# A change to a kernel

A Trainium2 kernel in Tile. Each change is traced through the code before it is run; then its result is given, and at the end why.

## The inputs

From the reference program:

~~~python
kernel_name = 'mk_conv_seq_d2_conv_nchw384_70bf76'
~~~

The reference program's inputs, by name, type and shape:

~~~text
x: float32 [8, 384, 32, 32]
L0_conv_w_qkv: float32 [1152, 384]
L0_conv_b_qkv: float32 [1152]
L0_conv_w_proj: float32 [384, 384]
L0_conv_b_proj: float32 [384]
L0_conv_g1: float32 [384]
L0_conv_beta1: float32 [384]
L0_conv_g2: float32 [384]
L0_conv_beta2: float32 [384]
L0_conv_w_fc1: float32 [1536, 384]
L0_conv_b_fc1: float32 [1536]
L0_conv_w_fc2: float32 [384, 1536]
L0_conv_b_fc2: float32 [384]
L1_conv_dw_w: float32 [384, 1, 7, 7]
L1_conv_dw_b: float32 [384]
L1_conv_ln_w: float32 [384]
L1_conv_ln_b: float32 [384]
L1_conv_w1: float32 [384, 1536]
L1_conv_b1: float32 [1536]
L1_conv_grn_gamma: float32 [1536]
L1_conv_grn_beta: float32 [1536]
L1_conv_w2: float32 [1536, 384]
L1_conv_b2: float32 [384]
~~~

## The kernel

This version passes the check below. Parts that the changes do not touch are left out, as marked.

~~~python
import heapq
from contextlib import ExitStack
import concourse.bass as bass
import concourse.tile as tile
from concourse import mybir
from concourse._compat import with_exitstack
from concourse.masks import make_identity
F32 = mybir.dt.float32
AF = mybir.ActivationFunctionType
ALU = mybir.AluOpType
AX = mybir.AxisListType
P = 128
B, C, H, W = 8, 384, 32, 32
N = H * W
CT = C // P
HEADS, HD = 8, 48
NP = HEADS // 2
HID = 4 * C
HT = HID // P
KS, PAD = 7, 3
HP, WP = H + 2 * PAD, W + 2 * PAD
NH = N // 2
KT = N // P
VW = HD + 1
# ... lines 25 to 30 stand in the diff
SUM_LOW, SUM_HIGH = 1e-25, 1e25
FORMS = (
    "-a11-a12+a31",
    "+a21+a22+a31+a32",
    "-a21-a22+a33",
    "a32",
    "+a21+a22+a31",
    "-a11-a12-a33",
    "+a11+a12",
    "+a22-a23-a33",
    "+a11+a12+a13-a23-a33",
    "+a12+a21+a31",
    "a33",
    "-a12+a23+a33",
    "-a12",
    "-a12+a13-a33",
    "-a23-a33",
# ... lines 48 to 53 left out
_WIDTHS = [
    ("bqk", 2 * CT), ("bv", NP), ("bproj", CT), ("g1", CT), ("beta1", CT), ("g2", CT), ("beta2", CT),
    ("bfc1", HT), ("bfc2", CT), ("dww", CT * KS * KS), ("dwb", CT), ("lnw", CT), ("lnb", CT),
    ("b1", HT), ("gamma", HT), ("gbeta", HT), ("b2", CT),
]
VEC, _n = {}, 0
for _name, _w in _WIDTHS:
    VEC[_name] = (_n, _w)
    _n += _w
NVEC = _n
class Flow:
    def __init__(self):
        self.now, self.n, self.due, self.inside = 0.0, 0, [], False
    def pe(self, us):
        self.now += us
        if self.inside:
            return
        self.inside = True
        while self.due and self.due[0][0] <= self.now:
            at, _, chain, paced = heapq.heappop(self.due)
            self._step(chain, at, paced)
        self.inside = False
    def _step(self, chain, at, paced):
        wait = next(chain, None)
        if wait is not None:
            self.n += 1
            heapq.heappush(self.due, ((at if paced else self.now) + wait, self.n, chain, paced))
    def spawn(self, chain, paced=False):
        self._step(chain, self.now, paced)
        return chain
    def finish(self, chain):
        if chain is None:
            return
        self.due = [d for d in self.due if d[2] is not chain]
        heapq.heapify(self.due)
        inside, self.inside = self.inside, True
        for _ in chain:
            pass
        self.inside = inside
@with_exitstack
def block_kernel(
# ... lines 95 to 101 left out
    wfc1: bass.AP,
# ... lines 103 to 106 left out
):
    nc = tc.nc
    PSUM = bass.MemoryType.PSUM
    const = ctx.enter_context(tc.tile_pool(name="const", bufs=1))
    one = ctx.enter_context(tc.tile_pool(name="one", bufs=1))
    two = ctx.enter_context(tc.tile_pool(name="two", bufs=2))
    three = ctx.enter_context(tc.tile_pool(name="three", bufs=3))
    ring = ctx.enter_context(tc.tile_pool(name="ring", bufs=9))
    small = ctx.enter_context(tc.tile_pool(name="small", bufs=4))
    dram = ctx.enter_context(tc.tile_pool(name="dram", bufs=4, space=bass.MemoryType.DRAM))
    ps_s = ctx.enter_context(tc.tile_pool(name="ps_s", bufs=2, space=PSUM))
    ps_o = ctx.enter_context(tc.tile_pool(name="ps_o", bufs=4, space=PSUM))
# ... lines 119 to 124 stand in the diff
    def half(h):
        return slice(h * NH, (h + 1) * NH)
    def image_of(t, b):
        return t[b] if isinstance(b, int) else t[bass.ds(b, 1)].rearrange("o c n -> (o c) n")
    def load_x(b, tag, parts=2, engine=nc.sync):
        xt = one.tile([P, CT, N], F32, tag=tag, name=f"{tag}_{b}")
        src = image_of(x, b).rearrange("(c p) n -> p c n", p=P)
        for i in range(parts):
            cols = slice(i * N // parts, (i + 1) * N // parts)
            engine.dma_start(out=xt[:, :, cols], in_=src[:, :, cols])
        return xt
# ... lines 136 to 144 left out
    pad = const.tile([P, CT, HP, WP], F32, name="pad")
    v = const.tile([P, KT, HEADS * VW + 64 - VW], F32, name="v")
    attn = const.tile([P, NP, NH], F32, name="attn")
# ... lines 148 to 152 left out
    bfc1 = const.tile([P, HT], F32, name="bfc1_f")
    b1 = const.tile([P, HT], F32, name="b1_f")
    b2 = const.tile([P, CT], F32, name="b2_f")
    def col(name, i):
        at, width = VEC[name]
        assert i < width
        return vec[:, at + i : at + i + 1]
    def inner(ct):
        return pad[:, ct, PAD : PAD + H, PAD : PAD + W]
    def image(ap):
        return ap.rearrange("p (h w) -> p h w", h=H)
    def o_tile(name):
        return ps_o.tile([P, NH], F32, tag="o", name=name)
    def weighted(dst, part, name, k):
        if k == 0:
            nc.vector.tensor_scalar(dst, part, col(name, 0), None, ALU.mult)
        else:
            nc.vector.scalar_tensor_tensor(dst, part, col(name, k), dst, ALU.mult, ALU.add)
    def column_sums(ps, i, weights, rows=slice(0, P)):
        nc.tensor.matmul(out=ps[rows, i : i + 1], lhsT=weights, rhs=ones[:, 0:1], start=True, stop=True)
        flow.pe(0.2)
    def columns(name):
        at, width = VEC[name]
        return vec[:, at : at + width]
    class Weights:
        def __init__(self, plan, held=None):
            self.todo = list(plan)
# ... lines 180 to 188 left out
        def load(self):
            if self.todo and self.todo[0][0][0] == self.held:
                self.owed += 1
            elif self.todo:
                key, source = self.todo.pop(0)
                t = ring.tile([P, 6 * P], F32, tag="w", name="_".join(str(k) for k in key))
                if source is not None:
                    nc.sync.dma_start(out=t[:, : source.shape[1]], in_=source)
                self.tiles[key] = t.rearrange("p (k o) -> p k o", o=P)
        def at(self, *key):
            return self.tiles[key]
        def used(self, *key):
            del self.tiles[key]
            self.load()
    def chunk(w, c):
        return w[:, c * 6 * P : (c + 1) * 6 * P]
# ... lines 205 to 210 stand in the diff
        at = ((m - 1) * HT + 4 * (k - 1)) * P
        return w[:, at : at + 4 * P]
    def plan_thirds(name, w, sums):
        plan = []
        for i, form in enumerate(FORMS):
            plain = form[0] == "a"
            plan.append(((name, i), block_of(w, int(form[1]), int(form[2])) if plain else sums[:, i, :]))
        return plan
    def plan_fc2_fast(tag):
        return plan_thirds(f"fc2_{tag}", wfc2, s_fc2)
    def plan_qk(tag):
        return [((f"qk_{tag}", m), s_qk[:, m, :]) for m in range(CT)]
    def plan_w1(tag, fast=True):
        plan = []
        for i in range(NC):
            plan.append(((f"w1_{tag}", i, "A"), chunk(w1, i)))
            if fast:
                plan.append(((f"w1_{tag}", i, "S"), s_w1[:, i, :, :].rearrange("p j o -> p (j o)")))
        return plan
    def plan_w2(tag, fast=True):
        if fast:
            return plan_thirds(f"w2_{tag}", w2, s_w2)
        return [((f"w2_{tag}", a), chunk(w2, c)) for c, a in enumerate(RAW)]
    def linear(lhsT, rhs, nk, name):
        ps = ps_s.tile([P, N], F32, tag="s", name=name)
        for k in range(nk):
            for h in range(2):
                nc.tensor.matmul(
                    out=ps[:, half(h)],
                    lhsT=lhsT(k),
                    rhs=rhs(k)[:, half(h)],
# ... lines 242 to 244 left out
            flow.pe(2 * U)
        return ps
    def linear_half(lhsT, rhs, nk, h, name):
        ps = o_tile(name)
# ... lines 249 to 261 left out
    def other_table(dst, src, function, **kw):
        nc.scalar.activation(dst, src, function, **kw)
        table[0] = None
    def token_sums(t, name, fold, wait):
# ... lines 266 to 271 left out
        rows = [slice(0, 64), slice(64, P)]
        parts = [(fold, slice(0, width))]
        if fold == "columns":
            parts = [(j, slice(j * width // 2, (j + 1) * width // 2)) for j in range(2)]
        for j, cols in parts:
# ... lines 277 to 279 left out
        for j, cols in parts:
# ... lines 281 to 286 left out
    def layernorm(src, dst, h, eps, g, name, switch, spare=None, spaced=False, slow=1.0, fold=None, wait=3.4, gentle=False):
        cols = h if isinstance(h, slice) else half(h)
# ... lines 289 to 301 left out
        totals = yield from token_sums(a, f"{name}_sum{h}", fold, wait)
        yield 0.8
        for ct in range(CT):
# ... lines 305 to 312 left out
        for ct in range(CT):
# ... lines 314 to 322 left out
        totals = yield from token_sums(squares[0], f"{name}_var{h}", fold, wait)
# ... lines 324 to 332 left out
        for ct in range(CT):
# ... lines 334 to 339 left out
        tiles = [three.tile([P, 2, NH], F32, tag="p", name=f"{name}_{i}") for i in range(2)]
        return [t[:, j, :] for t in tiles for j in range(2)]
    def abreast(*args, places=averages, fold=True, wait=3.4, gentle=False, factor=1.4):
# ... lines 343 to 347 left out
        while chains:
            waits = []
            for chain in list(chains):
                wait = next(chain, None)
                if wait is None:
                    chains.remove(chain)
                else:
                    waits.append(wait)
# ... lines 356 to 365 left out
    def qk(b, xn, weights=None):
        big = one.tile([P, HT * N], F32, tag="big", name=f"qk_{b}")
        parts = big[:, : 2 * NP * N].rearrange("p (i m n) -> p i m n", i=2, m=NP)
        moves = [(own, other) for i in range(2) for own, other in pieces(lambda m: parts[:, i, m, :])]
        def finish(i, m, src, cols=slice(0, N)):
            at = i * CT + m
            bias = bqk[:, at : at + 1]
            nc.scalar.activation(parts[:, i, m, cols], src, AF.Identity, bias=bias, scale=1.0 if i else SCALE)
# ... lines 374 to 387 left out
        def plain(i, m):
            finish(i, m, linear(*args(i, m), f"qk_{b}_{i * CT + m}"))
            move(i, m)
        def fast(m):
            b11, b12, b21, b22, b31, b32 = (xn[:, s, half(n)] for s in range(CT) for n in range(2))
            t1, t2, t3, t4 = (attn[:, i, :] for i in range(4))
            a11, a12, a13, _, a22, a23 = (wqk_sb[:, k, i * CT + m, :] for i in range(2) for k in range(CT))
            sums = weights.at(f"qk_{b}", m)
            s1, s2, s3, s4 = (sums[:, k, :] for k in range(4))
            c11, c12, c21, c22 = (parts[:, i, m, half(n)] for i in range(2) for n in range(2))
# ... lines 398 to 401 left out
            def product(*pairs):
                bank = o_tile(f"qk_{b}_{m}")
                accumulate(bank, list(pairs))
                return bank
            def plus(dst, bank, part):
# ... lines 407 to 438 left out
    def values(b, xn, tiles=range(KT)):
# ... lines 440 to 452 left out
        for ct in range(CT):
# ... lines 454 to 466 left out
    def average(b, qh, m, outs, sums, backs):
# ... lines 468 to 472 left out
        at = (qh * NP + m) * 8
        part = sums[:, at : at + 8]
        rows = attn[HD : HD + 65 : 64, m, :]
# ... lines 476 to 498 left out
    def attention(b, xt, qT, kT, last_tile, ready, first):
        sums = two.tile([P, 2 * NP * 8], F32, tag="sums", name=f"sums_{b}")
        outs, chains, ps, backs = {}, {}, {}, ({}, {})
# ... lines 502 to 517 left out
        def product(qh, m, t, p):
            if t == 0:
                for i in range(2):
                    outs[i] = o_tile(f"o_{b}_{qh}_{m}_{i}")
            for i in range(2):
                keys = slice(64 * i, 64 * i + 64)
                for j in range(2):
                    at = (2 * m + j) * VW
                    nc.tensor.matmul(
                        out=outs[i][64 * j : 64 * j + 64, :],
                        lhsT=v[keys, t, at : at + 64],
                        rhs=p[keys, j, :],
                        start=(t == 0),
                        stop=(t == KT - 1),
                    )
            flow.pe(U)
            if t == KT - 1:
                chains[qh, m] = flow.spawn(average(b, qh, m, dict(outs), sums, backs[qh]))
        steps = [(qh, m, t) for qh in range(2) for m in ORDER for t in range(KT)]
        ln_table()
        ln = None
        for n in range(len(steps) + 2):
# ... lines 540 to 549 left out
            if n - 2 == len(steps) // 2 + 6:
                for chain in first:
                    flow.finish(chain)
                xn = one.tile([P, CT, N], F32, tag="xn", name=f"xn2_{b}")
# ... lines 554 to 558 left out
                ln = layernorm(xt, xn, 0, eps0, "g2", f"ln2_{b}", False, spaced=True, slow=slow, fold="columns", wait=4.5)
                ln = flow.spawn(ln)
# ... lines 561 to 570 left out
    def exact_attention(xt, qT, kT):
        nc.vector.memset(attn, 0.0)
        for qt in range(N // P):
            for m in range(NP):
                for j in range(2):
                    q0 = qt * P
                    head = 2 * m + j
                    rows = slice(64 * j, 64 * j + HD)
# ... lines 579 to 586 left out
                    p = three.tile([P, N], F32, tag="p", name=f"xp_{tag}")
                    rsum = small.tile([P, 1], F32, tag="rsum", name=f"xrsum_{tag}")
                    nc.scalar.activation(p, s, AF.Exp, bias=nmax, accum_out=rsum)
                    nc.vector.reciprocal(rsum, rsum)
                    nc.vector.tensor_scalar(p, p, rsum, None, ALU.mult)
                    pT = three.tile([P, KT, P], F32, tag="p", name=f"xpT_{tag}")
                    for g in range(2):
# ... lines 594 to 597 left out
                        nc.scalar.copy(pT[:, 4 * g : 4 * g + 4, :], ps)
                    o = o_tile(f"xo_{tag}")
                    orow = slice(64 * j, 64 * j + HD)
# ... lines 601 to 608 left out
                    nc.vector.tensor_copy(attn[orow, m, q0 % NH : q0 % NH + P], o[orow, :P])
            if (qt + 1) * P % NH == 0:
                for own, other in pieces(lambda k: attn[:, k, :]):
                    nc.sync.dma_start(out=other, in_=own)
                proj("x", xt, qt * P // NH)
    def gelu_half(hid, m, h, xn, weights, wname, name):
        w = weights.at(wname, m // CM)[:, m % CM * CT : (m % CM + 1) * CT, :]
        ps = linear_half(lambda k: w[:, k, :], lambda k: xn[:, k, :], CT, h, f"{name}_{h}_{m}")
        other_table(hid[:, m, half(h)], ps, AF.Gelu, bias=bfc1[:, m : m + 1])
    def difference(dst, more, less):
        nc.scalar.mul(dst, less, -1.0)
        nc.gpsimd.dma_start(out=dst, in_=more, accum_op=ALU.add)
    def pad_half(xt, r, n):
        rows = slice(n * H // 2, (n + 1) * H // 2)
        nc.scalar.copy(inner(r)[:, rows, :], xt[:, r, half(n)].rearrange("p (h w) -> p h w", w=W))
# ... lines 624 to 633 stand in the diff
            if m == 3 and rest:
# ... lines 635 to 649 stand in the diff
        by_thirds(xt, hid, e, True, weights, f"fc2_{tag}", bias, lambda r, n: pad_half(xt, r, n), f"fc2_{b}")
    def by_thirds(xt, hid, e, made, weights, wname, column, done, name):
        b11, b12, b21, b22, b31, b32 = (
            [hid[:, 4 * k + 2 * i : 4 * k + 2 * i + 2, half(n)] for i in range(2)] for k in range(3) for n in range(2)
        )
        c11, c12, c21, c22, c31, c32 = (xt[:, r, half(n)] for r in range(CT) for n in range(2))
        spare = three.tile([P, 2, NH], F32, tag="p", name=f"{name}_spare")
        count = iter(range(len(FORMS)))
        def product(pairs):
            n = next(count)
            if n % 2:
                bank = ps_s.tile([P, 2, NH], F32, tag="s", name=f"{name}_p{n}")[:, 0, :]
            else:
                bank = o_tile(f"{name}_p{n}")
            w = weights.at(wname, n)
            accumulate(bank, [(w[:, k, :], pairs[k // 2][:, k % 2, :]) for k in range(4)])
            weights.used(wname, n)
            return bank
        def copy(dst, bank):
            nc.scalar.copy(dst, bank)
            return dst
        def temporary(key):
            return two.tile([P, NH], F32, tag="r", name=f"{name}_{key}")
        def bias(r, dst, part):
            nc.vector.scalar_tensor_tensor(dst, part, column(r), dst, ALU.add, ALU.add)
        def op(dst, x, y, which=ALU.add):
            nc.vector.tensor_tensor(dst, x, y, which)
        def both_pairs(dst, x, y, which=ALU.add):
            for i in range(2):
                op(dst[i], x[i], y[i], which)
                yield 1.6
        def adding(dst, src):
            for i in range(2):
                nc.gpsimd.dma_start(out=dst[i], in_=src[i], accum_op=ALU.add)
        making_e = None if made else flow.spawn(both_pairs(e, b11, b12, ALU.subtract), paced=True)
        n16 = copy(spare[:, 0, :], product(b12))
        bias(2, c31, product(b21))
# ... lines 687 to 698 left out
        n17 = copy(spare[:, 1, :], product(f))
# ... lines 700 to 729 left out
        op(c12, p, c12)
        op(c11, n18, c11)
        op(n17, n18, n17)
        op(c22, n17, c22)
        done(1, 1)
        bias(1, c21, n17)
        op(c12, product(b32), c12)
        done(0, 1)
        flow.finish(making_d)
        p = product(d)
        op(c11, p, c11)
        done(0, 0)
        op(c21, p, c21)
        done(1, 0)
    def mlp_by_halves(b, xt, xn, weights, ln, rest, between):
        hid = one.tile([P, HT * N], F32, tag="big", name=f"hid_{b}").rearrange("p (m n) -> p m n", m=HT)
        for h in range(2):
            wa, wb = f"fc1_{b}_{h}", f"fc2_{b}_{h}"
            flow.finish(ln)
            for m in range(HT):
                gelu_half(hid, m, h, xn, weights, wa, f"fc1_{b}")
                if m % CM == CM - 1:
                    weights.used(wa, m // CM)
                if m == 5 and h == 0:
                    rest()
                    ln = flow.spawn(layernorm(xt, xn, 1, eps0, "g2", f"ln2_{b}", True, slow=2.0))
                if m == HT - 1 and h == 0:
                    between(0, -1, ln)
            for ct in range(CT):
                keys = RAW[2 * ct : 2 * ct + 2]
                tiles = [weights.at(wb, key)[:, k, :] for key in keys for k in range(6)]
                ps = linear_half(lambda k: tiles[k], lambda k: hid[:, k, :], HT, h, f"fc2_{b}_{ct}_{h}")
                for key in keys:
                    weights.used(wb, key)
                add_first(xt, ct, h, ps)
                pad_half(xt, ct, h)
                between(h, ct)
    def keep(b, xt):
# ... lines 768 to 777 stand in the diff
                yield 1.0
# ... lines 779 to 800 stand in the diff
                        while quiet:
                            yield 1.0
                        yield 3.0
                    t = three.tile([P, NH], F32, tag="res", bufs=4, name=f"tap_{ct}_{i}_{h}")
                    y0 = dy + h * H // 2
                    window = pad[:, ct, y0 : y0 + H // 2, dx : dx + W]
                    tap = col("dww", ct * KS * KS + i)
                    nc.scalar.mul(t.rearrange("p (h w) -> p h w", w=W), window, tap)
                    nc.gpsimd.dma_start(out=acc[:, ct, half(h)], in_=t, accum_op=ALU.add)
                    yield us
            taken[ct] = flow.now + 8.0
        yield 8.0
        taken.clear()
    def block_differences(acc):
        b11, b12, b21, b22 = (acc[:, s, half(n)] for s in range(2) for n in range(2))
        t1, t2, t3, t4 = (attn[:, i, :] for i in range(4))
        yield 3.0
        for dst, one_, other in ((t1, b12, b11), (t2, b22, t1), (t3, b22, b12), (t4, b21, t2)):
            nc.vector.tensor_tensor(dst, one_, other, ALU.subtract)
            yield 1.2
    def grn_up(b, acc, weights, tag):
        y = one.tile([P, HT * N], F32, tag="big", name=f"y_{b}").rearrange("p (m n) -> p m n", m=HT)
        gx = small.tile([P, HT], F32, tag="gx", name=f"gx_{b}")
        b11, b12, b21, b22, b31, b32 = (acc[:, s, half(n)] for s in range(CT) for n in range(2))
        t1, t2, t3, t4 = (attn[:, i, :] for i in range(4))
        wa = f"w1_{tag}"
        spent = {}
        def finish(m):
            other_table(y[:, m, :], y[:, m, :], AF.Gelu, bias=b1[:, m : m + 1])
# ... lines 830 to 833 left out
        for i in range(HT // 2):
            j = i + HT // 2
            raw, sums = weights.at(wa, i, "A"), weights.at(wa, i, "S")
            a11, a12, a13, a22, a23 = (raw[:, k, :] for k in range(5))
            s1, s2, s3, s4 = (sums[:, k, :] for k in range(4))
            spent[i] = ps_s.tile([P, 2, NH], F32, tag="s", name=f"h_{b}_{i}_5")
            p5 = spent[i][:, 0, :]
            c11, c12, c21, c22 = (y[:, m, half(n)] for m in (i, j) for n in range(2))
            def product(*pairs):
                bank = o_tile(f"h_{b}_{i}")
                accumulate(bank, list(pairs))
                return bank
            def plus(dst, bank, part):
# ... lines 847 to 877 left out
    def grn_down_straight(b, y, kept, weights, tag, index, todo):
        rows = [r for r, _ in todo]
        res = []
# ... lines 881 to 883 left out
                t = three.tile([P, NH], F32, tag="res", bufs=4, name=f"res_{b}_{r}_{part.start}")[:, : part.stop - part.start]
                nc.sync.dma_start(out=t, in_=kept[r * P : (r + 1) * P, part])
                res.append(t)
        for _ in range(3):
# ... lines 888 to 904 left out
    LAST = [slice(i * W, j * W) for i, j in ((0, 13), (13, 22), (22, 32))]
    def places():
# ... lines 907 to 909 left out
        spans_a = [(flat(one.tile([P, CT, N], F32, tag="xn", name="y_xn")), 6), (flat(v), 6)]
# ... lines 911 to 914 left out
        def at(k, part):
            if part.start == 0:
                return a[k]
            return b[k][:, part.start - na : part.stop - na]
        return at
    def last_up(acc, y, n, gx, weights):
        part, wa = LAST[n], f"w1_{B - 1}_{n}"
# ... lines 922 to 933 left out
    def grn_scale(b, gx, weights, tag, y=None):
        other_table(gx, gx, AF.Sqrt)
        yield 6.5
        ps = o_tile(f"gxsum_{b}")
# ... lines 938 to 956 left out
    def scaled(b, w, key, spare=False):
# ... lines 958 to 977 left out
    def after(first, chain, us=0):
        if us:
            yield us
        while first is not None and first.gi_frame is not None:
            yield 1.0
        yield from chain
# ... lines 984 to 986 left out
    def folds(weights):
# ... lines 988 to 996 left out
        ps = o_tile("bv_f")
        for head in range(HEADS):
            j, m = head % 2, head // 2
            column_sums(ps, m, t[:, head * HD : (head + 1) * HD], slice(64 * j, 64 * j + HD))
        for j in range(2):
            rows = slice(64 * j, 64 * j + HD)
            nc.vector.tensor_tensor(bv[rows, :], ps[rows, :NP], columns("bv")[rows, :], ALU.add)
# ... lines 1004 to 1006 left out
        ps = o_tile("bfc1")
        for m in range(HT):
            column_sums(ps, m, u[:, m * P : (m + 1) * P])
        nc.vector.tensor_tensor(bfc1, ps[:, :HT], columns("bfc1"), ALU.add)
        ps = o_tile("bout")
        for ct in range(CT):
# ... lines 1013 to 1021 left out
    def prepare(weights, aside):
        def blocks(name):
            t = one.tile([P, CT, N], F32, tag="acc", name=name).rearrange("p c n -> p (c n)")
            return t.rearrange("p (j k o) -> p j k o", j=4, o=P)
        def sums(t):
            a11, a21, a22, a12 = (t[:, j] for j in range(4))
            nc.vector.tensor_tensor(a22, a21, a22, ALU.add)
            nc.vector.tensor_tensor(a21, a11, a21, ALU.subtract)
            nc.vector.tensor_tensor(a11, a22, a11, ALU.subtract)
            nc.vector.tensor_tensor(a12, a12, a11, ALU.subtract)
        order = ("S2", "S3", "S1", "S4")
        def load_blocks(w, name, *which):
            t = one.tile([P, CT, N], F32, tag="acc", name=name).rearrange("p c n -> p (c n)")
# ... lines 1035 to 1042 stand in the diff
            nc.vector.tensor_tensor(dst, x, y, ALU.subtract)
        def add(dst, x, y):
# ... lines 1045 to 1051 stand in the diff
            add(a23, a23, a33)
            add(a11, a11, a12)
            keep_form(6, a11)
            sub(a31, a31, a11)
            keep_form(0, a31)
            yield 2.0
            add(x, a11, a13)
            sub(x, x, a23)
            keep_form(8, x)
            nc.vector.scalar_tensor_tensor(y, a11, -1.0, a33, ALU.mult, ALU.subtract)
            keep_form(5, y)
            yield 2.0
            sub(z, a23, a12)
            keep_form(11, z)
            sub(a13, a13, a12)
            sub(a13, a13, a33)
            keep_form(13, a13)
            yield 2.0
            nc.vector.tensor_scalar(a12, a12, -1.0, None, ALU.mult)
# ... lines 1071 to 1080 stand in the diff
            add(a12, a12, a21)
            add(a12, a12, a31)
            keep_form(9, a12)
            yield 2.0
            add(a22, a21, a22)
            sub(a33, a33, a22)
            keep_form(2, a33)
            add(a22, a22, a31)
            keep_form(4, a22)
            add(a32, a32, a22)
            keep_form(1, a32)
        def shift_through_w1():
            for i in range(0, HT // 2, CT):
                t = one.tile([P, CT, N], F32, tag="xn", name=f"w1_lnb_{i}").rearrange("p c n -> p (c n)")
# ... lines 1095 to 1098 left out
                for r, order in enumerate(((0, 1, 2), (5, 3, 4))):
                    dst = t[:, :, order[0], :]
                    nc.vector.tensor_scalar(dst, dst, col("lnb", 0), None, ALU.mult)
                    for k in (1, 2):
                        nc.vector.scalar_tensor_tensor(dst, t[:, :, order[k], :], col("lnb", k), dst, ALU.mult, ALU.add)
                yield 5.0
                ps = ps_s.tile([P, N], F32, tag="s", name=f"b1_{i}")
                for r, a in enumerate((0, 5)):
# ... lines 1107 to 1110 left out
        def shift_through_w2():
            for r in range(CT):
# ... lines 1113 to 1117 left out
                for s in range(2):
                    g = columns("gbeta")[:, s * h : (s + 1) * h].unsqueeze(2).to_broadcast((P, h, P))
                    nc.vector.tensor_tensor(t[:, s], t[:, s], g, ALU.mult)
# ... lines 1121 to 1124 left out
                ps = ps_s.tile([P, N], F32, tag="s", name=f"b2_{r}")
                column_sums(ps, 0, t[:, 0, 0, :])
                nc.vector.tensor_tensor(b2[:, r : r + 1], ps[:, :1], col("b2", r), ALU.add)
        if aside:
            yield from shift_through_w1()
            return
        t = one.tile([P, CT, N], F32, tag="acc", name="qk_sums").rearrange("p c n -> p (c n)")
# ... lines 1132 to 1136 left out
        sub(t[:, 3], a12, t[:, 1])
        for j in range(4):
            nc.gpsimd.dma_start(out=s_qk[:, :, j * P : (j + 1) * P], in_=t[:, j])
        yield from forms("fc2", wfc2, s_fc2)
        weights.release()
        t = blocks("w1_sums")
        tiles = w1.rearrange("p (i a o) -> p i a o", a=6, o=P)
        for j, a in enumerate((0, 5, 3, 1)):
            nc.gpsimd.dma_start(out=t[:, j], in_=tiles[:, :, a, :])
        yield 22.0
        sums(t)
# ... lines 1148 to 1153 stand in the diff
        n = N // 4
        chains = [layernorm(xn, xn, slice(i * n, (i + 1) * n), eps0, "g1", "ln1_0", False) for i in range(4)]
        for step in range(2 * 3 + 9):
            for i, chain in enumerate(chains):
                if 0 <= step - 2 * i < 8:
                    next(chain, None)
            if step >= 8 and step % 2 == 0:
                i = (step - 8) // 2
                values(0, xn, range(2 * i, 2 * i + 2))
    def main():
        nc.gpsimd.memset(ones, 1.0)
# ... lines 1165 to 1168 left out
        xn = load_x(0, "xn", 4)
        nc.scalar.dma_start(out=vec, in_=vecs)
        load_wqkv(nc.scalar, nc.sync)
        nc.sync.dma_start(out=wproj_sb, in_=wproj.rearrange("p (c o) -> p c o", c=CT))
        ln_table()
        first_values(xn)
        nc.gpsimd.memset(bv, 0.0)
        nc.gpsimd.memset(pad, 0.0)
        nc.gpsimd.memset(low, 1.0)
        nc.gpsimd.memset(high, 1.0)
        make_identity(nc, ident)
        xt = load_x(0, "x", engine=nc.gpsimd)
# ... lines 1181 to 1187 stand in the diff
            plan += plan_w1(b - 1, b < B - 1)
            if b == B - 1:
                plan += plan_w1(f"{b}_0", False)
            plan += plan_w2(b - 1, b < B - 1)
            if b < B - 1:
                plan += plan_qk(b + 1)
        plan += plan_w1(f"{B - 1}_1", False) + plan_w1(f"{B - 1}_2", False)
        plan += plan_w2(f"{B - 2}_b", False)[4:] + plan_w2(B - 1, False)
        weights = Weights(plan, "fc2_0")
        t = three.tile([P, 2, NH], F32, tag="p", name="wqk_beta1").rearrange("p a n -> p (a n)")[:, : 2 * C]
        for k in range(CT):
            weighted(t, wqk_sb[:, k, :, :].rearrange("p m o -> p (m o)"), "beta1", k)
        ps = o_tile("bqk")
# ... lines 1201 to 1203 left out
        nc.vector.tensor_scalar(bqk[:, :CT], bqk[:, :CT], SCALE, None, ALU.mult)
        state = {"help": None, "xn": xn, "conv": None, "acc": None, "norm1": None, "norm3": None}
        kept = {}
        def start_conv(b, us, *first):
            acc = state["acc"] = one.tile([P, CT, N], F32, tag="acc", name=f"acc_{b}")
            taken = {}
            state["conv"] = flow.spawn(convolution(acc, us, first, taken=taken), paced=True)
            state["help"] = flow.spawn(help_convolution(acc, 2.7, taken), paced=True)
        def conv_norm(b, ln):
            if b > 0:
                acc = state["acc"]
                how = dict(wait=5.0) if b < B - 1 else dict(wait=3.4, factor=2.4)
                norm = abreast(acc, acc, eps1, "lnw", f"ln3_{b - 1}", True, **how)
                if b < B - 1:
                    norm = sequence(norm, block_differences(acc))
                state["norm3"] = flow.spawn(after(ln, after(state["help"], after(state["conv"], norm))))
        def next_norms(b):
# ... lines 1221 to 1223 left out
            if b + 1 < B:
# ... lines 1225 to 1236 left out
        def last_norm(part, slow):
            return layernorm(last, last, part, eps1, "lnw", f"ln3_{B - 1}", True, slow=slow)
        ready = [], []
        def last_convolution(h, ct, ln=None):
            if ct < 0:
                conv_norm(B - 1, ln)
                next_norms(B - 1)
                return
            ready[h].append(ct)
            if ct == 0:
                rows = (LAST[0].stop // W, H) if h else (0, LAST[0].stop // W)
                conv = convolution(last, 0.86 if h else 0.66, (), *rows, ready[h])
                state["conv"] = flow.spawn(after(state["conv"], conv), paced=True)
                if h == 0:
                    state["norm_a"] = flow.spawn(after(state["conv"], last_norm(LAST[0], 2.6)))
        for b in range(B):
            if b == 0:
                folding = flow.spawn(after(None, folds(weights), 8))
                preparing = flow.spawn(after(None, prepare(weights, False), 4))
                aside = flow.spawn(after(folding, prepare(weights, True), 4))
            q_and_k = qk(b, state["xn"], weights if b else None)
            ln2, rest, xn = attention(b, xt, *q_and_k, (folding, aside) if b == 0 else ())
            if b < B - 1:
                mlp(b, xt, xn, weights, b, ln2, rest, lambda: next_norms(b), lambda ln: conv_norm(b, ln))
            else:
                acc = state["acc"]
                mlp_by_halves(b, xt, xn, weights, ln2, rest, last_convolution)
            kept[b] = keep(b, xt)
            if b + 1 < B:
                acc = state["acc"]
            if b == 0:
                xt = load_x(b + 1, "x")
                flow.finish(preparing)
                start_conv(b, 1.6, (9, 1.65), (17, 4.4))
                next_values(1)
                continue
            if b < B - 1:
                xt = load_kept(b - 1, kept.pop(b - 1))
# ... lines 1275 to 1281 stand in the diff
                quiet.append("w2")
                grn_down(b - 1, y, xt, weights, b - 1, b - 1)
                quiet.clear()
                xt = load_x(b + 1, "x")
            else:
                norm_b = flow.spawn(after(state["conv"], last_norm(LAST[1], 1.0)))
                norm_c = flow.spawn(after(norm_b, last_norm(LAST[2], 1.2)))
                y, gx = grn_up_straight(b - 1, acc, weights, b - 1)
                scale = flow.spawn(grn_scale(b - 1, gx, weights, b - 1))
                flow.finish(state["norm_a"])
                sums = small.tile([P, CT, HT], F32, tag="gx_last", bufs=1, name="gx_last")
                y_last = places()
                last_up(last, y_last, 0, sums, weights)
                flow.finish(scale)
                halves = lambda k, part: y[:, k, part]
                blocks = [(r, half(n)) for r in range(CT) for n in range(2)]
# ... lines 1298 to 1301 left out
        last_up(last, y_last, 1, sums, weights)
        flow.finish(norm_c)
        for key in RAW[4:]:
            scaled(B - 2, weights.at(f"w2_{B - 2}_b", key), key, True)
        last_up(last, y_last, 2, sums, weights)
        gx = sums[:, 0, :]
        for i in range(1, CT):
            nc.vector.tensor_tensor(gx, gx, sums[:, i, :], ALU.add)
        scale = flow.spawn(grn_scale(B - 1, gx, weights, B - 1))
        grn_down_straight(*args, f"{B - 2}_b", B - 2, blocks[-1:])
        flow.finish(scale)
        blocks = [(r, part) for r in range(CT) for part in LAST]
        grn_down_straight(B - 1, y_last, kept[B - 1], weights, B - 1, B - 1, blocks)
# ... lines 1315 to 1317 left out
    def exact_path():
        load_wqkv(nc.scalar, nc.scalar)
        with tc.For_i(0, B) as b:
# ... lines 1321 to 1328 left out
            xn = one.tile([P, CT, N], F32, tag="xn", name="xn2_x")
            flow.finish(layernorm(xt, xn, 0, eps0, "g2", "ln2_x", True))
            ln = layernorm(xt, xn, 1, eps0, "g2", "ln2_x", True)
            mlp("x", xt, xn, weights, "x", ln, None)
            kept = keep("x", xt)
            acc = one.tile([P, CT, N], F32, tag="acc", name="acc_x")
# ... lines 1335 to 1344 left out
    ps = o_tile("n_fine")
# ... lines 1346 to 1352 left out
def _vectors(i):
# ... lines 1354 to 1363 left out
    parts = {
# ... lines 1365 to 1369 left out
        "g2": tiles(i["L0_conv_g2"]),
        "beta2": tiles(i["L0_conv_beta2"]),
        "bfc1": tiles(i["L0_conv_b_fc1"]),
# ... lines 1373 to 1383 left out
def _arrays(i):
    import numpy as np
    def rows(a):
# ... lines 1387 to 1407 left out
def kernel(**inputs):
# ... lines 1409 to 1413 left out
    for name, a in _arrays(inputs).items():
        a = np.ascontiguousarray(a)
        arrays[f"in_{name}"] = a
        args.append(nc.dram_tensor(f"in_{name}", a.shape, mybir.dt.from_np(a.dtype), kind="ExternalInput").ap())
    args.append(nc.dram_tensor("out_y", (B, C, N), F32, kind="ExternalOutput").ap())
# ... lines 1419 to 1422 left out
~~~

## The check

Each version is built for the chip and then run in the instruction-level simulator with its race detector on. The run must end, and the outputs must be finite and agree with the reference within bounds. A version can fail by a data race, a semaphore race, a deadlock, NaN or inf, wrong values, a read of memory that it has not written, or a refusal by the build. The simulator fills memory that was never written with NaN and refuses most reads of bytes that still belong to an earlier tile. Tile gives a tile its slot at its first write; tiles of one tag take their slots in the order in which the code first writes them, while other ready work may be reordered; a deadlock over slots is found when the kernel is built. The race detector takes semaphore waits and drains, with what follows from them, as order. Queue order serves between TensorE's matmuls and transposes, except in the row-tile case below; on another engine it does not order a compute instruction's write after an earlier compute instruction's read, whatever the distance. It also counts as data races, when nothing orders them, two engines on one PSUM bank and 32-partition quadrant, reads included; two matmuls from different row tiles of one tiling mode into one bank and quadrant; and two Pool instructions in which different Q7 cores both read or both write the same 16 partitions, the cores being counted from each operand's start partition. A wait on an engine's compute instruction covers its earlier compute instructions. Most reads of SBUF or PSUM bytes last written under another tensor's name are refused, padding included.

## Change 1, to the kernel above

~~~diff
--- before.py
+++ after.py
@@ -25,6 +25,7 @@
 CM = 2
 NC = HT // CM
 U = 0.857
+FAST = 2
 HELPED = 7
 SCALE = HD ** -0.5
 EPS0, EPS1, GRN_EPS = 1e-5, 1e-6, 1e-6
@@ -119,6 +120,7 @@
     flow = Flow()
     quiet = []
     s_fc2 = dram.tile([P, len(FORMS), 4 * P], F32, tag="s_fc2", bufs=1, name="s_fc2")
+    s_fc1 = dram.tile([P, 4, len(FORMS), P], F32, tag="s_fc1", bufs=1, name="s_fc1")
     s_w2 = dram.tile([P, len(FORMS), 4 * P], F32, tag="s_w2", bufs=1, name="s_w2")
     s_qk = dram.tile([P, CT, 4 * P], F32, tag="s_qk", bufs=1, name="s_qk")
     s_w1 = dram.tile([P, HT // 2, 4, P], F32, tag="s_w1", bufs=1, name="s_w1")
@@ -205,6 +207,12 @@
     RAW = ("A11", "A12", "A21", "A22", "A31", "A32")
     def plan_fc1(tag):
         return [((f"fc1_{tag}", c), chunk(wfc1, c)) for c in range(NC)]
+    def plan_fc1_fast(tag):
+        plan = []
+        for g in range(FAST):
+            for i, (k, l) in enumerate(((0, 6), (6, 12), (12, 15))):
+                plan.append(((f"fc1f_{tag}", g, i), s_fc1[:, g, k:l, :].rearrange("p i o -> p (i o)")))
+        return plan
     def plan_fc2(tag):
         return [((f"fc2_{tag}", a), chunk(wfc2, c)) for c, a in enumerate(RAW)]
     def block_of(w, m, k):
@@ -624,10 +632,90 @@
     def add_first(xt, r, n, bank):
         dst = xt[:, r, half(n)]
         nc.vector.scalar_tensor_tensor(dst, bank, col("bfc2", r), dst, ALU.add, ALU.add)
+    def quarter(i, base=0):
+        return slice(base + i * NH // 2, base + (i + 1) * NH // 2)
+    def quarter_sums(xn, t):
+        b11, b12, b21, b22, b31, b32 = (xn[:, k, quarter(n, NH)] for k in range(3) for n in range(2))
+        e, f, h, e2, g, f2, h2, g2, f3, d = t
+        minus = ((e, b11, b12), (f, e, b21), (h, e, b31), (f3, f2, g2), (d, g2, b31))
+        plus = ((e2, h, b12), (g, b22, f), (f2, f, b12), (h2, h, b32), (g2, g, b32))
+        for n, (dst, x, y) in enumerate(minus[:3] + plus + minus[3:]):
+            nc.vector.tensor_tensor(dst, x, y, ALU.subtract if n < 3 or n > 7 else ALU.add)
+            if n % 2:
+                yield 1.0
+    def fc1_group(hid, group, xn, sums, weights, wname, name, late):
+        b12, b21, b22, b31, b32 = (xn[:, k, quarter(n, NH)] for k, n in ((0, 1), (1, 0), (1, 1), (2, 0), (2, 1)))
+        e, f, h, e2, g, f2, h2, g2, f3, d = sums
+        right = (b12, b21, e, b22, f, h, e2, g, b31, f2, h2, g2, f3, b32, d)
+        m = 3 * group
+        c11, c12, c21, c22, c31, c32 = (hid[:, m + r, quarter(n, NH)] for r in range(3) for n in range(2))
+        r = two.tile([P, NH], F32, tag="r", name=f"{name}_n{group}")
+        n16, n17 = (r[:, quarter(i)] for i in range(2))
+        def bank(key, wide=False):
+            tag = f"{name}_{group}_{key}"
+            return (ps_s.tile([P, 2, NH], F32, tag="s", name=tag)[:, 0, :] if wide else o_tile(tag))[:, : NH // 2]
+        def product(i, ps, more=False):
+            w = weights.at(wname, group, i // 6)[:, i % 6, :]
+            nc.tensor.matmul(out=ps, lhsT=w, rhs=right[i], start=not more, stop=True, skip_group_check=more)
+            flow.pe(U / 2)
+            return ps
+        def op(dst, x, y, which=ALU.add):
+            nc.vector.tensor_tensor(dst, x, y, which)
+        def lately():
+            if late:
+                late.pop(0)()
+        def gelu(r):
+            dst = hid[:, m + r, half(1)]
+            return lambda: other_table(dst, dst, AF.Gelu, bias=bfc1[:, m + r : m + r + 1])
+        y = product(6, bank("y"))
+        nc.scalar.copy(c11, y)
+        t = product(2, bank("t"))
+        nc.scalar.mul(c21, t, -1.0)
+        x = product(0, bank("x", True))
+        nc.scalar.copy(n16, x)
+        z = product(10, bank("z"))
+        product(5, y, True)
+        lately()
+        product(1, t, True)
+        op(n16, y, n16)
+        x = product(3, bank("u", True))
+        op(c32, x, n16)
+        v_ = product(12, bank("v"))
+        op(c32, c32, z, ALU.subtract)
+        x = product(4, bank("w", True))
+        lately()
+        op(n17, x, n16)
+        op(c31, t, n17)
+        product(13, y, True)
+        nc.scalar.copy(c12, y)
+        op(c12, c12, z, ALU.subtract)
+        op(c12, c12, v_)
+        lately()
+        product(11, v_, True)
+        x = product(14, bank("q", True))
+        op(c11, v_, c11)
+        product(9, v_, True)
+        op(c21, x, c21)
+        product(7, z, True)
+        product(8, x, True)
+        op(n17, v_, n17, ALU.subtract)
+        op(c22, z, n17)
+        op(c21, c21, n17)
+        op(c11, x, c11)
+        for i in range(3):
+            weights.used(wname, group, i)
+        while late:
+            lately()
+        late += [gelu(2), gelu(1), gelu(0)]
     def mlp(b, xt, xn, weights, tag, ln, rest, before_fc2=None, behind_ln=None):
         hid = one.tile([P, HT * N], F32, tag="big", name=f"hid_{b}").rearrange("p (m n) -> p m n", m=HT)
+        wa = f"fc1_{tag}"
+        fast = FAST if isinstance(b, int) and b > 0 else 0
+        if fast:
+            t = three.tile([P, 2, NH], F32, tag="p", name=f"fc1_t_{b}")
+            sums = [t[:, i // 2, quarter(i % 2)] for i in range(4)]
+            sums += [hid[:, m, quarter(i, NH)] for m in range(HT - 3, HT) for i in range(2)]
         e = [three.tile([P, 2, NH], F32, tag="p", name=f"fc2_e_{b}_{i}") for i in range(2)]
-        wa = f"fc1_{tag}"
         flow.finish(ln)
         for m in range(HT):
             gelu_half(hid, m, 0, xn, weights, wa, f"fc1_{b}")
@@ -635,15 +723,49 @@
                 rest()
                 slow = 1.2 if b == 1 else 1.0
                 ln = flow.spawn(layernorm(xt, xn, 1, eps0, "g2", f"ln2_{b}", True, slow=slow))
+                making = flow.spawn(after(ln, quarter_sums(xn, sums), 1)) if fast else None
                 behind_ln(ln)
+            if fast and m < 3 * fast and m % CM == CM - 1:
+                weights.used(wa, m // CM)
         flow.finish(ln)
-        for m in range(HT):
+        def difference_of(i):
+            two_tiles = hid[:, 2 * i : 2 * i + 2, :]
+            difference(e[i], two_tiles[:, :, half(0)], two_tiles[:, :, half(1)])
+        if fast:
+            flow.finish(making)
+            plain = iter(range(3 * fast, HT))
+            late = []
+            for g in range(fast):
+                for _ in range(2 if g == 0 else HT - 3 * fast - 5):
+                    m = next(plain)
+                    gelu_half(hid, m, 1, xn, weights, wa, f"fc1_{b}")
+                    if m % CM == CM - 1:
+                        weights.used(wa, m // CM)
+                fc1_group(hid, g, xn, sums, weights, f"fc1f_{tag}", f"fc1_{b}", late)
+                if g == 1:
+                    late.append(lambda: difference_of(0))
+                if g == 2:
+                    late.append(lambda: difference_of(1))
+            for m in plain:
+                if late:
+                    late.pop(0)()
+                gelu_half(hid, m, 1, xn, weights, wa, f"fc1_{b}")
+                if late:
+                    late.pop(0)()
+                if m % CM == CM - 1:
+                    weights.used(wa, m // CM)
+            for do in late:
+                do()
+            if fast < 2:
+                difference_of(0)
+            if fast < 3:
+                difference_of(1)
+        for m in range(0 if not fast else HT, HT):
             gelu_half(hid, m, 1, xn, weights, wa, f"fc1_{b}")
             if m % CM == CM - 1:
                 weights.used(wa, m // CM)
             if m in (3, 5):
-                two_tiles = hid[:, m - 3 : m - 1, :]
-                difference(e[(m - 3) // 2], two_tiles[:, :, half(0)], two_tiles[:, :, half(1)])
+                difference_of((m - 3) // 2)
         if before_fc2:
             before_fc2()
         bias = lambda r: col("bfc2", r)
@@ -768,10 +890,20 @@
         kept = dram.tile([C, N], F32, tag="kept", name=f"kept_{b}")
         nc.sync.dma_start(out=kept.rearrange("(c p) n -> p c n", p=P), in_=xt)
         return kept
+    TAPS = [KS * PAD + PAD] + [i for i in range(KS * KS) if i % KS != PAD and i != KS * PAD + PAD - 1]
+    TAPS += [KS * PAD + PAD - 1] + [i for i in range(KS * KS) if i % KS == PAD and i != KS * PAD + PAD]
+    def inside(dy, dx, y0, y1):
+        rows = slice(max(y0, PAD - dy), min(y1, H + PAD - dy))
+        return rows, slice(max(0, PAD - dx), min(W, W + PAD - dx))
+    def size(dy, dx, y0, y1):
+        rows, cols = inside(dy, dx, y0, y1)
+        return 120 + (rows.stop - rows.start) * (cols.stop - cols.start)
     def convolution(acc, us, first=(), y0=0, y1=H, ready=tuple(range(CT)), taken=None):
         done = [0] * CT
         ct, n = None, 0
         taps = KS * KS - (HELPED if taken is not None else 0)
+        shares = [size(*divmod(i, KS), y0, y1) for i in TAPS[:taps]]
+        shares = [taps * s / sum(shares) for s in shares]
         while min(done) < taps:
             left = [c for c in ready if done[c] < taps and not (taken and taken.get(c, 0) > flow.now)]
             if not left:
@@ -779,22 +911,24 @@
                 continue
             ct = min([c for c in left if c != ct] or left, key=lambda c: done[c])
             i = done[ct]
-            dy, dx = divmod(i, KS)
-            window = pad[:, ct, dy + y0 : dy + y1, dx : dx + W]
-            dst = image(acc[:, ct, :])[:, y0:y1, :]
-            tap = col("dww", ct * KS * KS + i)
+            share = shares[i]
+            dy, dx = divmod(TAPS[i], KS)
+            rows, cols = inside(dy, dx, y0, y1)
+            window = inner(ct)[:, rows.start + dy - PAD : rows.stop + dy - PAD, cols.start + dx - PAD : cols.stop + dx - PAD]
+            dst = image(acc[:, ct, :])[:, rows, cols]
+            tap = col("dww", ct * KS * KS + TAPS[i])
             if i == 0:
                 nc.vector.tensor_scalar(dst, window, tap, col("dwb", ct), ALU.mult, ALU.add)
             else:
                 nc.vector.scalar_tensor_tensor(dst, window, tap, dst, ALU.mult, ALU.add)
             done[ct] += 1
             n += 1
-            yield next((early for m, early in first if n <= m), us)
+            yield share * next((early for m, early in first if n <= m), us)
     def help_convolution(acc, us, taken):
         yield 8.0
         for ct in reversed(range(CT)):
             taken[ct] = float("inf")
-            for i in range(KS * KS - HELPED, KS * KS):
+            for i in TAPS[KS * KS - HELPED :]:
                 dy, dx = divmod(i, KS)
                 for h in range(2):
                     if quiet:
@@ -1035,8 +1169,15 @@
             parts = []
             for j, (m, k) in enumerate(which):
                 parts.append(t[:, j * 4 * P : (j + 1) * 4 * P])
-                nc.gpsimd.dma_start(out=parts[j], in_=block_of(w, m, k))
+                load_block(parts[j], w, m, k)
             return parts
+        def load_block(dst, w, m, k):
+            if w is wfc1:
+                dst = dst.rearrange("p (g o) -> p g o", o=P)
+                src = w.rearrange("p (g m k o) -> p g m k o", m=3, k=3, o=P)[:, :, m - 1, k - 1, :]
+            else:
+                src = block_of(w, m, k)
+            nc.gpsimd.dma_start(out=dst, in_=src)
         def spare(name):
             return three.tile([P, NH], F32, tag="res", bufs=4, name=name)
         def sub(dst, x, y):
@@ -1045,7 +1186,10 @@
             nc.vector.tensor_tensor(dst, x, y, ALU.add)
         def forms(name, w, store):
             def keep_form(i, t):
-                nc.gpsimd.dma_start(out=store[:, i, :], in_=t)
+                if w is wfc1:
+                    nc.gpsimd.dma_start(out=store[:, :, i, :], in_=t.rearrange("p (g o) -> p g o", o=P))
+                else:
+                    nc.gpsimd.dma_start(out=store[:, i, :], in_=t)
             a11, a12, a31, a33, a13, a23 = load_blocks(w, f"{name}_a", (1, 1), (1, 2), (3, 1), (3, 3), (1, 3), (2, 3))
             x, y, z = (spare(f"{name}_{k}") for k in "xyz")
             yield 16.0
@@ -1071,10 +1215,15 @@
             keep_form(12, a12)
             nc.vector.tensor_scalar(a23, a23, -1.0, None, ALU.mult)
             keep_form(14, a23)
+            if w is wfc1:
+                nc.vector.tensor_scalar(a33, a33, -1.0, None, ALU.mult)
+                keep_form(10, a33)
             a21, a22, a31, a32, a33, a12 = load_blocks(w, f"{name}_b", (2, 1), (2, 2), (3, 1), (3, 2), (3, 3), (1, 2))
             x, y = spare(f"{name}_v"), spare(f"{name}_w")
-            nc.gpsimd.dma_start(out=x, in_=block_of(w, 2, 3))
+            load_block(x, w, 2, 3)
             yield 25.0
+            if w is wfc1:
+                keep_form(3, a32)
             add(x, x, a33)
             sub(y, a22, x)
             keep_form(7, y)
@@ -1148,6 +1297,7 @@
         yield 4.0
         for j, key in enumerate(order):
             nc.gpsimd.dma_start(out=s_w1[:, :, int(key[1]) - 1, :], in_=t[:, j])
+        yield from forms("fc1", wfc1, s_fc1)
         yield from shift_through_w2()
         yield from forms("w2", w2, s_w2)
     def first_values(xn):
@@ -1181,7 +1331,7 @@
         plan = plan_fc1(0) + plan_fc2_fast(0) + plan_qk(1)
         for b in range(1, B):
             if b < B - 1:
-                plan += plan_fc1(b) + plan_fc2_fast(b)
+                plan += plan_fc1(b) + plan_fc1_fast(b) + plan_fc2_fast(b)
             else:
                 for h in range(2):
                     plan += plan_fc1(f"{b}_{h}") + plan_fc2(f"{b}_{h}")
@@ -1275,7 +1425,7 @@
             flow.finish(state["norm3"])
             if b < B - 1:
                 y, gx = grn_up(b - 1, acc, weights, b - 1)
-                start_conv(b, 1.65 if b == B - 2 else 1.7, (26, 2.2), (27, 9.0), (35, 4.4))
+                start_conv(b, 1.55 if b == B - 2 else 1.58, (26, 2.1), (27, 9.0), (35, 4.4))
                 scale = flow.spawn(grn_scale(b - 1, gx, weights, b - 1, y))
                 next_values(b + 1)
                 flow.finish(scale)
~~~

### Trace

1. Diff, in order.
 - `FAST = 2`.
 - New DRAM tile `s_fc1` [128, 4, 15, 128].
 - `plan_fc1_fast`: six ring tiles per image, tag "w".
 - `quarter`, `quarter_sums`, `fc1_group`: tags "s", "o", "r", 256-column operands.
 - `mlp`: a tag "p" tile `fc1_t`, ten sums, early `used`, delayed Gelus, moved `difference`.
 - Convolution: permuted `TAPS`, clipped windows, scaled waits.
 - `load_block` and `keep_form` for `wfc1`; forms 10 and 3 stored.
 - `forms("fc1", ...)` before `shift_through_w2`; the plan gains the fast tiles; new convolution pacing.

2. Who writes `s_fc1`, and are all 15 forms there? `forms` keeps 6, 0, 8, 5, 11, 13, 12, 14, then new 10, new 3, then 7, 9, 2, 4, 1. That is all 15, for four groups each. `keep_form` pairs `store[:, :, i, :]` [128,4,128] with a 512-column tile viewed as (4,128). `load_block` indexes `wfc1` as (g m k o); `gelu_half` takes block m·3+k, so output tile 3g+r is group g, row r. The layouts agree. Form 10 is stored as −a33, negated after `y` (form 5) has used a33; a33 is reloaded unnegated in the second set. Form 3 is queued before a32 is overwritten, and Tile tracks that write after read.

3. Is any `s_fc1` load traced before the stores? The ring has 9 slots. The plan begins fc1_0 (6), fc2_0 (15), qk_1 (3), fc1_1 (6), fc1f_1. When all 15 fc2_0 tiles are used, nine are loaded ahead: qk_1 and fc1_1 exactly. The first fc1f_1 load therefore comes with the first `used` of qk_1, in the b = 1 pass. `flow.finish(preparing)` follows the b = 0 `mlp`, so every store is already traced. The margin is one tile, and it holds.

4. Ring order inside `mlp`. At entry c0–c5 and f00–f02 are held. First half: m = 1, 3, 5 release c0, c1, c2, loading f10–f12. Second half: m = 6, 7 release c3; group 0 releases f00–f02; m = 8 is alone (`HT - 6 - 5` = 1); group 1 releases f10–f12; m = 9 releases c4, m = 11 releases c5. Every tile is loaded before its use. Release order differs from load order, but the loads that might wait for c4 are fc2 tiles, which nothing before m = 9 needs. The third tile is 384 columns, indices 0–2, and `i % 6` for 12–14 is 0–2.

5. Is the arithmetic right? Sums: e=b11−b12, f=e−b21, h=e−b31, e2=b11−b31, g=f+b22, f2=b11−b21, h2=h+b32, g2=g+b32, f3=f2−g2, d=g2−b31. n16 = p6+p5+p0 = a31b12−a33h; c32 = p3+n16−p10 gives a31b12+a32b22+a33b32. c31 = p1+p2+p4+n16 gives a31b11+a32b21+a33b31. c12 = p6+p5+p13−p10+p12 gives a11b12+a12b22+a13b32. c11 = p6+p11+p12+p14+p8 gives a11b11+a12b21+a13b31. n17 becomes p12+p11+p9−p4−n16; c21 = −p2+p14+n17 gives a21b11+a22b21+a23b31, and c22 = p10+p7+n17 gives a21b12+a22b22+a23b32. All six close, including −a33.

6. Accumulation after a read: `start=not more` resumes y, t, v, z and q after engines have read them. Each product has its own bank (`o_tile`, or the first half of a two-bank "s" tile), so no other `first_mm` clears its bits; the Trainium skill's PSUM page says a matmul without it adds where bits are set, and allows a synchronised mid-group read. Each `tensor_tensor` has at most one PSUM input. ACT's copy of y and VectorE's read of y share a bank; they are accesses of one tile, which Tile serializes.

7. PSUM slots: y, t, z, v take all four "o" slots; x, u, w, q alternate in two "s" slots, each released before the next pair needs it. Could a chain's "o" tile traced between z and v block v? y is freed by `product(13, y)` and its copy, neither needing v, but both are traced after v's first write, so this rests on where the chains' tiles fall. Likely closed.

8. Overwritten sums: g, f2, h2, g2, f3, d lie in the second half of hid tiles 9–11. Before group 1 ends only m = 6, 7, 8 are written plainly, and groups write tiles 0–5. m = 9–11 follow. `flow.finish(ln)` and `flow.finish(making)` precede the first read. Delayed Gelus: group 0's three run inside group 1's `lately`; group 1's run around m = 9 and 10, then difference 0 at m = 10. Difference 1 reads tiles 2 and 3 at the end, after tile 3's Gelu. No half-finished tile is read. In the exact path `fast` is 0 and the old loop runs.

9. Tag "p" has three slots: `fc1_t`, e[0], e[1], then `spare`, with two more from `weight_places`. `fc1_t` is freed by group products that need no e. If the `weight_places` tiles come between, t plus two fits, and e[0] is first written after group 1 and can take t's slot. Where the norm's `weight_places` tiles fall against e and spare depends on pacing in lines left out; printed lines show no cycle, though this stays the one open timing risk.

10. Convolution. `TAPS`: 24, then 41 off-centre-column taps without 23, then 23, then six centre-column: 49. The helper takes `TAPS[42:]`, seven taps; its window still reads the padded image and its `tap` index is the tap itself. The first tap, 24, gives rows y0..y1 and all columns, so acc is fully written first. Clipping: dy = 0 over rows 0–13 gives 3–13, reading inner rows 0–10; dy = 6 over 22–32 gives 22–29, reading 25–32. Skipped positions multiply zeros. Shares sum to `taps`. Is acc of ct = 2 written before the helper's accumulate? Three first taps are about 2.5 apart, so ct = 2 starts near 5, under the helper's 8.

11. Weighing: values, first writes, ring order and legality close. The riskiest new access is the fc1f_1 load from `s_fc1`, closed by `flow.finish(preparing)` before the first qk_1 `used`. Remaining doubt is a slot cycle on tag "p", driven by unseen pacing. The forecast is that the version passes.

Verdict before the run: it passes the check (chance of passing: 75 in 100).

### Result

The version passed the check. It also gave the right result on a Trainium2 chip.

## Why change 1 passed

A near version deadlocked:

~~~text
DeadlockException: Deadlock detected!
Tile fc1_t_1_3230 (needed by I-3386, InstTensorTensor from kernel.py::643) is waiting for a slot of tag 'p' of pool 'three' (bufs=3); all of that tag's slots are held by fc1_t_1_3227, fc1_t_1_3228, fc1_t_1_3229.
Tile fc2_1_1_3458 (needed by I-3459, InstDMACopy from kernel.py::198) is waiting for a slot of tag 'w' of pool 'ring' (bufs=9); all of that tag's slots are held by fc1_1_4_1975, fc1_1_5_1984, fc1f_1_0_0_2105, fc1f_1_0_1_2152, fc1f_1_0_2_2218, fc1f_1_1_0_3258, fc1f_1_1_1_3309, fc1f_1_1_2_3332, fc2_1_0_3411.
If the tiles on a line above must be live at the same time, raise bufs= for their tag or give some of them another tag.
[cut]
~~~

From that version to this one:

~~~diff
--- before.py
+++ after.py
@@ -657,5 +657,5 @@
         def product(i, ps, more=False):
             w = weights.at(wname, group, i // 6)[:, i % 6, :]
-            nc.tensor.matmul(out=ps, lhsT=w, rhs=right[i], start=not more, stop=True)
+            nc.tensor.matmul(out=ps, lhsT=w, rhs=right[i], start=not more, stop=True, skip_group_check=more)
             flow.pe(U / 2)
             return ps
@@ -713,8 +713,7 @@
         fast = FAST if isinstance(b, int) and b > 0 else 0
         if fast:
-            sums = [three.tile([P, 2, NH], F32, tag="p", name=f"fc1_t_{b}")[:, i // 2, quarter(i % 2)] for i in range(4)]
-            for j in range(3):
-                t = three.tile([P, NH], F32, tag="res", bufs=4, name=f"fc1_t_{b}_{j}")
-                sums += [t[:, quarter(i)] for i in range(2)]
+            t = three.tile([P, 2, NH], F32, tag="p", name=f"fc1_t_{b}")
+            sums = [t[:, i // 2, quarter(i % 2)] for i in range(4)]
+            sums += [hid[:, m, quarter(i, NH)] for m in range(HT - 3, HT) for i in range(2)]
         e = [three.tile([P, 2, NH], F32, tag="p", name=f"fc2_e_{b}_{i}") for i in range(2)]
         flow.finish(ln)
@@ -738,5 +737,5 @@
             late = []
             for g in range(fast):
-                for _ in range(2):
+                for _ in range(2 if g == 0 else HT - 3 * fast - 5):
                     m = next(plain)
                     gelu_half(hid, m, 1, xn, weights, wa, f"fc1_{b}")
~~~

It could most easily have broken over slots. Pool `three` gives tag "p" three slots. This version makes one tile, `t = three.tile([P, 2, NH], F32, tag="p", name=f"fc1_t_{b}")`, and slices four sums from it; the other six lie in the second halves of `hid` tiles 9 to 11, which need no slot.

The near version called `three.tile(...)` inside the comprehension, `for i in range(4)`. That made four separate tiles, each with one quarter used. The message shows it: `fc1_t_1_3230` waits for tag "p", all three slots held by `fc1_t_1_3227`, `3228` and `3229`. Those are read by the group products, which need all the sums, so none can be released before the fourth is written. The ring line follows: `fc2_1_1_3458` waits because the fc1 and fc1f weights ahead are not used up. The rule, that one tag's tiles share `bufs` slots, is stated in the message.

With sums kept in `hid`, overwriting must wait: `range(2 if g == 0 else HT - 3 * fast - 5)` gives 2 and then 1 plain tiles, so only m = 6, 7, 8 are written before group 1 ends. The near version's `range(2)` would have reached m = 9. That mix with sums in `hid` is not run. `skip_group_check=more` also differs; no printed message shows its effect.

The trace in hindsight. The forecast was right. Steps 8 and 9 decided it: step 9 counts one `fc1_t` tile against three slots, and step 8 finds `hid` tiles 9 to 11 untouched until group 1 ends.

Step 9 left open where the `weight_places` tiles fall, resting on left-out lines; the pass settles that doubt for this build. Step 7's question about another "o" tile between z and v was also left to where the chains' tiles fall; the pass shows no cycle there.

Step 10's "Three first taps are about 2.5 apart" is rough: in `yield share * next(..., us)` tap 24 has a share of about 1.11, so the wait is about 2.3 with the `early` value 2.1 of the middle images and about 1.8 with the 1.65 of b = 0. Its conclusion stands: ct = 2 starts at about 4.7 or 3.7, under the helper's 8.

To carry over. When a change adds scratch tiles to a shared tag, count `tile()` calls, comprehensions included, against `bufs`; where scratch moves into a buffer filled later, list which writes come before its last read.
